# A change to a kernel

A Trainium2 kernel in raw Bass. Each change is traced through the code before it is run; then its result is given, and at the end why.

## The inputs

The reference program's inputs, by name, type and shape:

~~~text
x: float32 [10000, 512]
src: int32 [2500]
dst: int32 [2500]
edge_attr_8: float32 [2500, 8]
edge_weight: float32 [2500]
node_vec: float32 [10000]
L0_gnn_ln_g: float32 [512]
L0_gnn_ln_b: float32 [512]
L0_gnn_Wq: float32 [512, 512]
L0_gnn_bq: float32 [512]
L0_gnn_Wk: float32 [512, 512]
L0_gnn_bk: float32 [512]
L0_gnn_Wv: float32 [512, 512]
L0_gnn_bv: float32 [512]
L0_gnn_W1: float32 [512, 512]
L0_gnn_b1: float32 [512]
L0_gnn_W2: float32 [512, 512]
L0_gnn_b2: float32 [512]
L1_gnn_W0_1: float32 [512, 512]
L1_gnn_W1_1: float32 [512, 512]
L1_gnn_b1: float32 [512]
L1_gnn_W0_2: float32 [512, 512]
L1_gnn_W1_2: float32 [512, 512]
L1_gnn_b2: float32 [512]
~~~

## The kernel

This version passes the check below. Parts that the changes do not touch are left out, as marked.

~~~python
from contextlib import ExitStack
import concourse.bass as bass
from concourse import mybir
ALU = mybir.AluOpType
ACT = mybir.ActivationFunctionType
AX = mybir.AxisListType
F32 = mybir.dt.float32
F32R = mybir.dt.float32r
BF16 = mybir.dt.bfloat16
I32 = mybir.dt.int32
P = 128
D = 512
KC = D // P
H = 8
HD = D // H
T = 125
EPS = 1e-5
FAR = 1000000
GAP = -3.0e38
WS = D
SRC, DST, EW, RANKB, DIAG = WS + H, WS + H + 1, WS + H + 2, WS + H + 3, WS + H + 4
ROW = DIAG + 4
FIELDS = ROW - WS
class Tile:
    def __init__(self, turn, c, unroll, count):
        self.turn, self.c, self.unroll, self.count = turn, c, unroll, count
        self.t = c if turn is None else turn * unroll + c
    def later(self, k):
        return Tile(self.turn, self.c + k, self.unroll, self.count)
    def buf(self, m=2):
        return self.c % m
    def use(self, m=2):
        return self.c // m if self.turn is None else self.turn * (self.unroll // m) + self.c // m
    def early(self, k):
        return self.turn is None and self.c < k
    def exists(self):
        return self.turn is not None or 0 <= self.c < self.count
def tiles(eng, step, count, unroll=2, before=0, after=0):
    for c in range(-before, unroll):
        step(Tile(None, c, unroll, count))
    with eng.Fori(1, count // unroll - 1) as turn:
        for c in range(unroll):
            step(Tile(turn, c, unroll, count))
    for c in range(count - unroll, count + after):
        step(Tile(None, c, unroll, count))
def steps_ahead(step, first, end, count, unroll):
    for c in range(first, end):
        step(Tile(None, c, unroll, count))
def at(part, a):
    if a.exists():
        part(a)
def alone(eng):
    eng.nop(nofuse=True)
def build(nc, x, src, dst, attr, ew, node_vec, ln_g, ln_b, wq, bq, wk, bk, wv, bv, w1, b1, w2, b2,
          w01, w11, gb1, w02, w12g, gb2, out):
    N = x.shape[0]
    E = src.shape[0]
    NT, ET = N // T, E // T
    SCALE = HD ** -0.5
    CENTRE = N * E // 2
    def dram(name, shape, dt):
        return nc.dram_tensor(name, shape, dt, kind="Internal").ap()
    by_src = dram("by_src", (E, ROW), F32)
    x_by_src = dram("x_by_src", (E, D), F32)
    by_dst = dram("by_dst", (E + 1, 4), F32)
    x_new = dram("x_new", (E, D), F32)
    z_rows = dram("z_rows", (E, D), F32)
    z2_rows = dram("z2_rows", (E, D), F32)
    neigh = dram("neigh", (E, 2 * D), F32)
    neigh1 = dram("neigh1", (E, D), F32)
    slot_src = dram("slot_src", (N, 1), I32)
    slot_dst = dram("slot_dst", (N, 1), I32)
    src_col = src.rearrange("(p t) -> p t", p=T)
    dst_col = dst.rearrange("(p t) -> p t", p=T)
    ew_col = ew.rearrange("(p t) -> p t", p=T)
    vec_rows = node_vec.rearrange("(n o) -> n o", o=1)
    whole = ExitStack()
    def holder(stack):
        def sb(name, shape, dt=F32):
            return stack.enter_context(nc.sbuf_tensor(name, shape, dt))
        def ps(name, shape=(P, D)):
            return stack.enter_context(nc.psum_tensor(name, list(shape), F32))
        return sb, ps
    part_sems = []
    def sem(name):
        part_sems.append(nc.alloc_semaphore(name))
        return part_sems[-1]
    def end_part():
        nc.clear_and_free_semaphores(part_sems)
        nc.all_engine_barrier()
        part_sems.clear()
    def sems(name, n=2):
        return [sem(f"{name}_buf{i}") for i in range(n)]
    def weight_rows(w):
        return w.rearrange("(k p) n -> p k n", p=P)
    def columns(v):
        return v.rearrange("(k p) -> p k", p=P)
    def row_for_all(v, n=T):
        return v.rearrange("(o d) -> o d", o=1).to_broadcast([n, v.shape[0]])
    def chunks(a):
        return a.rearrange("p (k c) -> p k c", k=KC)[:, :, 0:T]
    def transpose_tile(bank, rows, ident):
        for k in range(KC):
            last = nc.tensor.transpose(bank[:, P * k:P * k + T], rows[:, P * k:P * (k + 1)], ident[0:T, 0:T])
        return last
    def product(bank, hi, lo, w):
        w_hi, w_lo = w
        n = 0
        for k in range(KC):
            for a, b in ((hi, w_hi), (hi, w_lo), (lo, w_hi)):
                last = nc.tensor.matmul(bank[0:T, :], a[:, k, 0:T], b[:, k, :], start=(n == 0), stop=(n == 3 * KC - 1))
                n += 1
        return last
    whole.enter_context(nc.allow_non_contiguous_dma(reason="small columns"))
    with whole:
        sb, _ = holder(whole)
        ident = sb("ident", [P, P])
        eps = sb("eps", [P, 3])
        conv2_w = [sb(f"w_slot0_{p}", [P, KC, D], F32R) for p in ("hi", "lo")]
        dense2_w = [sb(f"w_slot1_{p}", [P, KC, D], F32R) for p in ("hi", "lo")]
        q_w, k_w = conv2_w, dense2_w
        attn_w = [sb(f"w_attn_{p}", [P, KC, D], F32R) for p in ("hi", "lo")]
        dense1_w = [sb(f"w_dense1_{p}", [P, KC, D], F32R) for p in ("hi", "lo")]
        conv1_w = [sb(f"w_conv1_{p}", [P, KC, D], F32R) for p in ("hi", "lo")]
        half_c = sb("half_c", [T, D])
        neigh_b = sb("neigh_b", [T, 2 * D])
        with ExitStack() as ph:
            sb, ps = holder(ph)
            v_w = [sb(f"w_v_{p}", [P, KC, D], F32R) for p in ("hi", "lo")]
            q_bias, k_bias, v_bias = (sb(f"{n}_bias", [T, D]) for n in "qkv")
            edge_i = sb("edge_i", [T, 2, ET], I32)
            edge_f = sb("edge_f", [T, 3, ET])
            attr_s = sb("attr_s", [T, ET, H])
            key_row = sb("key_row", [T, 2, E])
            key_col = sb("key_col", [T, 2, ET])
            sums = sb("sums", [T, 2, ET])
            with ExitStack() as ph0:
                sb0, ps0 = holder(ph0)
                stage = [sb0(f"stage{i}", [P, KC, D]) for i in range(2)]
                gain = sb0("gain", [P, KC])
                shift = sb0("shift", [P, KC])
                node_row = sb0("node_row", [T, E], I32)
                number = sb0("number", [T, E], I32)
                number_c = sb0("number_c", [T, ET], I32)
                far = sb0("far", [T, NT], I32)
                sentinel = sb0("sentinel", [1, 4])
                bias_ps = [ps0(f"bias_ps{i}") for i in range(2)]
# ... lines 148 to 156 left out
                def _(sp):
                    sp.dma_start(gain[:, :], columns(ln_g)).then_inc(small_in, 16)
                    sp.dma_start(shift[:, :], columns(ln_b)).then_inc(small_in, 16)
                    for i, w in enumerate((wq, wk, wv)):
                        if i >= 2:
                            sp.wait_ge(w_done, i - 1)
                            sp.wait_ge(bias_mm, i - 1)
                        sp.dma_start(stage[i % 2][:, :, :], weight_rows(w)).then_inc(w_in[i % 2], 16)
                    sp.wait_ge(made, 4)
                    sp.dma_start(slot_src.rearrange("(p t) o -> p (t o)", p=T), far[:, :]).then_inc(far_out, 16)
                    sp.dma_start(slot_dst.rearrange("(p t) o -> p (t o)", p=T), far[:, :]).then_inc(far_out, 16)
                    sp.dma_start(by_dst[E:E + 1, :], sentinel[:, :]).then_inc(far_out, 16)
                    sp.wait_ge(far_out, 48)
                @block.scalar
                def _(act):
                    act.dma_start(node_row[:, :], row_for_all(src)).then_inc(rows_in, 16)
                    act.dma_start(edge_i[:, 0, :], src_col).then_inc(small_in, 16)
                    act.dma_start(edge_i[:, 1, :], dst_col).then_inc(small_in, 16)
                    act.dma_start(edge_f[:, 2, :], ew_col).then_inc(small_in, 16)
                    act.dma_start(attr_s[:, :, :], attr.rearrange("(p t) h -> p t h", p=T)).then_inc(small_in, 16)
                    for b, v in ((q_bias, bq), (k_bias, bk), (v_bias, bv)):
                        act.dma_start(b[:, :], row_for_all(v)).then_inc(bias_in, 16)
                    act.wait_ge(keys_done, 1)
                    act.dma_start(node_row[:, :], row_for_all(dst)).then_inc(rows_in, 16)
                    act.wait_ge(small_in, 96)
                    for i, w in enumerate((q_w, k_w, v_w)):
                        act.wait_ge(w_in[i % 2], 16 * (i // 2 + 1))
                        for k in range(KC):
                            last = nc.scalar.activation(w[0][:, k, :], stage[i % 2][:, k, :], ACT.Copy, scale=gain[:, k:k + 1])
                        last.then_inc(w_high, 1)
                @block.gpsimd
                def _(pool):
                    nc.gpsimd.memset(ident[:, :], 0.0).then_inc(ident0, 1)
                    nc.gpsimd.iota(number[:, :], [[1, E]], base=-CENTRE, channel_multiplier=0).then_inc(made, 1)
                    nc.gpsimd.iota(number_c[:, :], [[1, ET]], base=-CENTRE, channel_multiplier=ET).then_inc(made, 1)
                    nc.gpsimd.iota(far[:, :], [[0, NT]], base=FAR, channel_multiplier=0).then_inc(made, 1)
                    nc.gpsimd.memset(sentinel[:, :], -1.0).then_inc(made, 1)
                    pool.wait_ge(ident0, 1)
                    nc.gpsimd.affine_select(out=ident[:, :], in_=ident[:, :], compare_op=ALU.not_equal, fill=1.0,
                                            base=0, pattern=[[-1, P]], channel_multiplier=1).then_inc(ident1, 1)
# ... lines 197 to 226 left out
                def _(pe):
                    pe.wait_ge(small_in, 96)
                    for i in range(3):
                        pe.wait_ge(w_in[i % 2], 16 * (i // 2 + 1))
                        if i >= 2:
                            pe.wait_ge(bias_done, i - 1)
                        for k in range(KC):
                            last = nc.tensor.matmul(bias_ps[i % 2][0:T, :], shift[:, k:k + 1].to_broadcast([P, T]),
                                                    stage[i % 2][:, k, :], start=(k == 0), stop=(k == KC - 1))
                        last.then_inc(bias_mm, 1)
            end_part()
            with ExitStack() as ph1:
# ... lines 239 to 264 left out
                UN = 4
                block = ph1.enter_context(nc.Block())
                @block.gpsimd
                def _(pool):
# ... lines 269 to 308 left out
                    def step(a):
                        at(multiply, a.later(-1))
                        at(fetch, a.later(4))
                        at(send_x, a.later(2))
                        at(send_row, a.later(-1))
                    tiles(pool, step, ET, UN, before=4, after=1)
                    for b4 in range(4):
                        pool.wait_ge(sent_row[b4], 16 * (ET // 4))
                        pool.wait_ge(sent_x[b4], 16 * (ET // 4))
                @block.scalar
                def _(act):
# ... lines 320 to 338 left out
                    def rank_src(a):
                        rank(a, 0)
                    def rank_dst(a):
                        rank(a, 1)
                    def step(a):
                        at(deviation, a.later(3))
                        at(rank_src, a.later(2))
                        at(high, a.later(1))
                        at(rank_dst, a.later(2))
                    tiles(act, step, ET, UN, before=3)
                @block.vector
                def _(dve):
# ... lines 351 to 427 left out
                    def step(a):
                        at(v_rows, a.later(-1))
                        at(stats, a.later(3))
                        at(scores, a.later(-1))
                        at(moments, a.later(3))
                        at(norm, a.later(2))
                        at(weigh, a.later(-1))
                        at(q_rows, a)
                        at(keep_diag, a.later(3))
                        at(reciprocal, a.later(3))
                        at(place, a.later(2))
                        at(low, a.later(1))
                        at(k_rows, a)
                    tiles(dve, step, ET, UN, before=3, after=1)
                @block.tensor
                def _(pe):
                    def turn(a):
                        b = a.buf()
                        pe.wait_ge(p_xh, a.t + 1)
                        if not a.early(1):
                            pe.wait_ge(p_lo, a.t)
                        for j in range(2):
                            last = transpose_tile(tp[j], xh[j][b], ident)
                        last.then_inc(p_t, 1)
                    def project(a, n):
                        b = a.buf()
                        side, w, free = ((0, q_w, p_q), (1, k_w, p_k), (1, v_w, p_v))[n]
                        pe.wait_ge(p_lo, a.t + 1)
                        if not a.early(2):
                            pe.wait_ge(free, a.t - 1)
                        product(qkv[n][b], hi[side][b], lo[side][b], w).then_inc(p_mm[n], 1)
                    def step(a):
                        if a.exists():
                            project(a, 0)
                        at(turn, a.later(1))
                        if a.exists():
                            project(a, 1)
                            project(a, 2)
                    tiles(pe, step, ET, UN, before=1)
        end_part()
        by_dst_s = whole.enter_context(nc.sbuf_tensor("by_dst_s", [T, ET, 4], F32))
        near = whole.enter_context(nc.sbuf_tensor("src_fields", [T, ET, FIELDS], F32))
        place_i = whole.enter_context(nc.sbuf_tensor("place_i", [T, 4, ET], I32))
        PLACE, SLOT, RB, SRCI = range(4)
        rec_den = whole.enter_context(nc.sbuf_tensor("rec_den", [T, ET, H], F32))
        e_col = whole.enter_context(nc.sbuf_tensor("e_col", [T, ET, H], F32))
        prev_key = whole.enter_context(nc.sbuf_tensor("prev_key", [T, ET + 1], F32))
        last_row = whole.enter_context(nc.sbuf_tensor("last_row", [T, 1], F32))
        with ExitStack() as ph:
            sb, ps = holder(ph)
            R = H + 1
            QT = 4
            NB = ET // QT
# ... lines 481 to 508 left out
            def _(sp):
                sp.dma_start(near[:, :, :], by_src[:, WS:ROW].rearrange("(t p) f -> p t f", p=T)).then_inc(s_in, 16)
                sp.dma_start(b1_col[:, :], columns(b1)).then_inc(s_small, 16)
                sp.dma_start(stage[0][:, :, :], weight_rows(w2)).then_inc(s_w_in[0], 16)
                sp.dma_start(half_c[:, :], row_for_all(b2)).then_inc(s_bias, 16)
                sp.dma_start(neigh_b[:, 0:D], row_for_all(gb1)).then_inc(s_bias, 16)
                sp.dma_start(neigh_b[:, D:2 * D], row_for_all(gb2)).then_inc(s_bias, 16)
                sp.dma_start(w1_rows[:, :, :], weight_rows(w1)).then_inc(s_w1_in, 16)
                for i in range(1, len(loads)):
                    if i >= 4:
                        sp.wait_ge(s_lo, i - 3)
                        sp.wait_ge(s_cmm, 1)
                    sp.dma_start(stage[i % 4][:, :, :], weight_rows(loads[i][0])).then_inc(s_w_in[i % 4], 16)
            @block.gpsimd
            def _(pool):
                nc.gpsimd.iota(place_i[:, PLACE, :], [[T, ET]], base=0, channel_multiplier=1).then_inc(s_pos, 1)
                nc.gpsimd.memset(last_row[:, :], 0.0).then_inc(s_pos, 1)
                pool.wait_ge(s_pos, 2)
                nc.gpsimd.affine_select(out=last_row[:, :], in_=last_row[:, :], compare_op=ALU.not_equal, fill=1.0,
                                        base=-(T - 1), pattern=[[0, 1]], channel_multiplier=1).then_inc(s_pos, 1)
                for i, (_, w) in enumerate(loads):
                    pool.wait_ge(s_hi, i + 1)
                    for k in range(KC):
                        last = nc.gpsimd.tensor_tensor(w[1][:, k, :], stage[i % 4][:, k, :], w[0][:, k, :].bitcast(F32), ALU.subtract)
                    last.then_inc(s_lo, 1)
# ... lines 534 to 545 left out
                def high_w12(m):
                    act.wait_ge(s_w12, m + 1)
                    nc.scalar.activation(attn_w[0][:, m, :], two[:, :], ACT.Copy).then_inc(s_w12h, 1)
# ... lines 549 to 569 left out
                def low_w12(m):
                    dve.wait_ge(s_w12h, m + 1)
                    nc.vector.tensor_tensor(attn_w[1][:, m, :], two[:, :], attn_w[0][:, m, :].bitcast(F32), ALU.subtract).then_inc(s_w12l, 1)
# ... lines 573 to 632 left out
            def _(pe):
                def wide_at(t):
                    return banks[0:R, t // QT, (t % QT) * T:(t % QT + 1) * T]
                pe.wait_ge(s_in, 16)
                for t in range(ET):
# ... lines 638 to 690 left out
        dfield = whole.enter_context(nc.sbuf_tensor("dfield", [T, ET, 4], F32))
        dprev = whole.enter_context(nc.sbuf_tensor("dprev", [T, ET + 1], F32))
        dnext = whole.enter_context(nc.sbuf_tensor("dnext", [T, ET], F32))
        dplace = whole.enter_context(nc.sbuf_tensor("dplace", [T, 3, ET], I32))
        in_place = whole.enter_context(nc.sbuf_tensor("in_place", [T, ET], I32))
        hidden_parts = ExitStack()
        m_all = hidden_parts.enter_context(nc.sbuf_tensor("m_all", [T, ET, D], F32))
        with ExitStack() as ph:
# ... lines 699 to 727 left out
            UN = 4
            block = ph.enter_context(nc.Block())
            @block.sync
            def _(sp):
                def load_v(a):
                    b = a.buf()
                    if not a.early(2):
                        sp.wait_ge(a_wv, a.t - 1)
                    sp.dma_start(vrow[b][:, :], by_src[bass.ds(a.t * T, T), 0:D]).then_inc(a_v[b], 16)
                def load_x(a):
                    b = a.buf()
                    if not a.early(2):
                        sp.wait_ge(a_u, a.t - 1)
                    sp.dma_start(xrow[b][:, :], x_by_src[bass.ds(a.t * T, T), :]).then_inc(a_x[b], 16)
                def store_u(a):
                    b = a.buf()
                    sp.wait_ge(a_u, a.t + 1)
                    sp.dma_start(x_new[bass.ds(a.t * T, T), :], u[b][:, :]).then_inc(a_u_out[b], 16)
                def store_z(a):
                    b = a.buf()
                    sp.wait_ge(a_zcp, a.t + 1)
                    sp.dma_start(z_rows[bass.ds(a.t * T, T), :], z[b][:, :]).then_inc(a_z_out[b], 16)
                def step(a):
                    at(load_v, a.later(4))
                    at(store_z, a.later(-3))
                    at(load_x, a.later(1))
                    at(store_u, a.later(-1))
                tiles(sp, step, ET, UN, before=4, after=3)
                for b in range(2):
                    sp.wait_ge(a_u_out[b], 16 * (ET // 2))
                    sp.wait_ge(a_z_out[b], 16 * (ET // 2))
            @block.gpsimd
            def _(pool):
                bound = {"N": pool.to_reg(N - 1), "E": pool.to_reg(E - 1)}
                def step(a):
                    b, n = a.buf(), a.use()
                    if not a.early(2):
                        pool.wait_ge(a_slot[b], 16 * n)
                        pool.wait_ge(a_brow[b], 16 * n)
                    nc.gpsimd.tensor_copy(pidx[b][:, 0:3], place_i[:, 0:3, bass.ds(a.t, 1)].rearrange("p j o -> p (j o)"))
                    nc.gpsimd.tensor_copy(brow[b][:, :], by_dst_s[:, bass.ds(a.t, 1), :].rearrange("p o f -> p (o f)")).then_inc(a_idx, 1)
                    pool.wait_ge(a_idx, a.t + 1)
                    alone(pool)
                    pool.indirect_dma_start(by_dst, bass.IndirectOffsetOnAxis(ap=pidx[b][:, RB:RB + 1], axis=0), brow[b][:, :], None,
                                            bounds_check=bound["E"], oob_is_err=False).then_inc(a_brow[b], 16)
                    alone(pool)
                    pool.indirect_dma_start(slot_src, bass.IndirectOffsetOnAxis(ap=pidx[b][:, SLOT:SLOT + 1], axis=0),
                                            pidx[b][:, PLACE:PLACE + 1], None,
                                            bounds_check=bound["N"], oob_is_err=False).then_inc(a_slot[b], 16)
                tiles(pool, step, ET)
                for b in range(2):
                    pool.wait_ge(a_slot[b], 16 * (ET // 2))
# ... lines 780 to 796 left out
                def send_slot(a):
# ... lines 798 to 803 left out
                    pool.indirect_dma_start(slot_dst, bass.IndirectOffsetOnAxis(ap=didx[b4][:, 0:1], axis=0), didx[b4][:, 1:2], None,
                                            bounds_check=bound["N"], oob_is_err=False).then_inc(a_dslot[b4], 16)
                tiles(pool, send_slot, ET, UN)
                for b4 in range(4):
                    pool.wait_ge(a_dslot[b4], 16 * (ET // 4))
# ... lines 809 to 821 left out
                def look_and_keep(a):
                    at(look, a)
                    at(keep, a.later(-3))
                tiles(pool, look_and_keep, ET, UN, after=3)
            @block.scalar
            def _(act):
                def now(a):
                    if not a.early(2):
                        act.wait_ge(a_key, a.t - 1)
                    nc.scalar.copy(key_now[a.buf()][:, :], near[:, bass.ds(a.t, 1), SRC - WS:SRC - WS + 1].rearrange("p o f -> p (o f)"))\
                        .then_inc(a_now, 1)
# ... lines 833 to 873 left out
                def step(a):
                    at(high_x, a.later(-1))
                    at(keep_z, a.later(-2))
                    at(now, a.later(4))
                    at(keep_total, a.later(2))
                    at(high_v, a.later(1))
                    at(deviation, a)
                    at(norm, a)
                    at(keep_m, a.later(-1))
                tiles(act, step, ET, UN, before=4, after=2)
            @block.vector
            def _(dve):
# ... lines 886 to 938 left out
                def step(a):
                    at(low_x, a.later(-1))
                    at(values, a.later(1))
                    at(prepare, a.later(3))
                    at(add, a)
                    at(low_v, a.later(1))
                    at(scale, a)
                tiles(dve, step, ET, UN, before=3, after=1)
            @block.tensor
            def _(pe):
                def keys(a):
                    b = a.buf()
                    if not a.early(1):
                        pe.wait_ge(a_m, a.t)
                    pe.wait_ge(a_now, a.t + 1)
                    nc.tensor.transpose(keys_ps[0:T, 0:T], key_now[b][:, :].to_broadcast([T, T]), ident[0:T, 0:T])\
                        .then_inc(a_key, 1)
                def sums_of(a):
                    b = a.buf()
                    pe.wait_ge(a_m, a.t + 1)
                    pe.wait_ge(a_wv, a.t + 1)
                    if not a.early(2):
                        pe.wait_ge(a_tot, a.t - 1)
                    nc.tensor.matmul(sum_ps[b][0:T, :], match[b][:, 0, :], wvs[b][:, :], start=True, stop=False)
                    if a.early(1):
                        pe.wait_ge(a_zero, 1)
                    else:
                        pe.wait_ge(a_tot, a.t)
                    nc.tensor.matmul(sum_ps[b][0:T, :], match[b][:, 1, :], total[1 - b][:, :], start=False, stop=True).then_inc(a_sum, 1)
                def attend(a):
                    b = a.buf()
                    pe.wait_ge(a_lv, a.t + 1)
                    if not a.early(1):
                        pe.wait_ge(a_u, a.t)
                    product(attn_ps, hi_v[b], lo_v[b], attn_w).then_inc(a_attn, 1)
                def turn_v(a):
                    b = a.buf()
                    pe.wait_ge(a_val, a.t + 1)
                    if not a.early(1):
                        pe.wait_ge(a_lv, a.t)
                    transpose_tile(tp_v, vals[b], ident).then_inc(a_tv, 1)
                def turn_x(a):
                    b = a.buf()
                    pe.wait_ge(a_x1, a.t + 1)
                    if not a.early(1):
                        pe.wait_ge(a_lx, a.t)
                    transpose_tile(tp_x, x1[b], ident).then_inc(a_tx, 1)
                def convolve_rows(a):
                    b = a.buf()
                    pe.wait_ge(a_lx, a.t + 1)
                    if not a.early(1):
                        pe.wait_ge(a_mcp, a.t)
                    product(m_ps, hi_x[b], lo_x[b], dense1_w).then_inc(a_mmm, 1)
                    if not a.early(1):
                        pe.wait_ge(a_zcp, a.t)
                    product(z_ps, hi_x[b], lo_x[b], conv1_w).then_inc(a_zmm, 1)
                def step(a):
                    at(keys, a.later(3))
                    at(sums_of, a.later(2))
                    at(attend, a)
                    at(turn_v, a.later(1))
                    at(convolve_rows, a.later(-1))
                    at(turn_x, a)
                tiles(pe, step, ET, UN, before=3, after=1)
        end_part()
        def sum_by_dst(first, nodes=None):
            c0 = 0 if first else D
            nm = "c1" if first else "c2"
            stores = 32 if first else 16
            with ExitStack() as ph:
                sb, ps = holder(ph)
                g = [sb(f"{nm}_g{b}", [T, D]) for b in range(4)]
                key_now = [sb(f"{nm}_key_now{b}", [T, 1]) for b in range(2)]
                match = [sb(f"{nm}_match{b}", [T, 2, T]) for b in range(4)]
                total = [sb(f"{nm}_total{b}", [T, D]) for b in range(2)]
                res = [sb(f"{nm}_res{b}", [T, D]) for b in range(4)]
                pidx = [sb(f"{nm}_idx{b}", [T, 1], I32) for b in range(4)]
                keys_ps = [ps(f"{nm}_keys{b}") for b in range(2)]
                sum_ps = [ps(f"{nm}_sum{b}") for b in range(4)]
                s_g, s_out = sems(f"{nm}_g", 4), sems(f"{nm}_out", 4)
                s_key, s_m, s_sum, s_tot, s_res, s_idx, s_zero, s_now = (
                    sem(f"{nm}_{n}") for n in ("key", "m", "sum", "tot", "res", "idx", "zero", "now"))
                UN = 4
                block = ph.enter_context(nc.Block())
                @block.sync
                def _(sp):
                    if nodes:
                        nodes[0](sp, 1)
                    def step(a):
                        b4 = a.buf(4)
                        sp.wait_ge(s_res, a.t + 1)
                        sp.dma_start(neigh[bass.ds(a.t * T, T), c0:c0 + D], res[b4][:, :]).then_inc(s_out[b4], 16)
                        if first:
                            sp.dma_start(neigh1[bass.ds(a.t * T, T), :], res[b4][:, :]).then_inc(s_out[b4], 16)
                    tiles(sp, step, ET, UN)
                    if nodes:
                        nodes[0](sp, 2)
                    for b4 in range(4):
                        sp.wait_ge(s_out[b4], stores * (ET // 4))
                @block.gpsimd
                def _(pool):
                    bound = {"N": pool.to_reg(N - 1), "E": pool.to_reg(E - 1)}
                    def step(a):
                        b4, n = a.buf(4), a.use(4)
                        if not a.early(4):
                            pool.wait_ge(s_sum, a.t - 3)
                            pool.wait_ge(s_g[b4], 16 * n)
                        nc.gpsimd.tensor_copy(pidx[b4][:, :], dplace[:, 2, bass.ds(a.t, 1)]).then_inc(s_idx, 1)
                        pool.wait_ge(s_idx, a.t + 1)
                        alone(pool)
                        pool.indirect_dma_start(g[b4][:, :], None, z_rows if first else z2_rows,
                                                bass.IndirectOffsetOnAxis(ap=pidx[b4][:, 0:1], axis=0),
                                                bounds_check=bound["E"], oob_is_err=False).then_inc(s_g[b4], 16)
                    tiles(pool, step, ET, UN)
                    if nodes:
                        nodes[1](pool, 1)
                @block.scalar
                def _(act):
                    def now(a):
                        if not a.early(2):
                            act.wait_ge(s_key, a.t - 1)
                        nc.scalar.copy(key_now[a.buf()][:, :], dfield[:, bass.ds(a.t, 1), 0:1].rearrange("p o f -> p (o f)")).then_inc(s_now, 1)
                    def keep_total(a):
                        b, b4 = a.buf(), a.buf(4)
                        act.wait_ge(s_sum, a.t + 1)
                        nc.scalar.activation(total[b][:, :], sum_ps[b4][0:T, :], ACT.Copy).then_inc(s_tot, 1)
                    def step(a):
                        at(keep_total, a)
                        at(now, a.later(4))
                    tiles(act, step, ET, UN, before=4)
                    if nodes:
                        nodes[2](act, 1)
                @block.vector
                def _(dve):
                    nc.vector.memset(total[1][:, :], 0.0).then_inc(s_zero, 1)
                    def prepare(a):
                        b, b4 = a.buf(), a.buf(4)
                        dve.wait_ge(s_key, a.t + 1)
                        if not a.early(4):
                            dve.wait_ge(s_sum, a.t - 3)
                        nc.vector.tensor_scalar(match[b4][:, 0, :], keys_ps[b][0:T, 0:T],
                                                dfield[:, bass.ds(a.t, 1), 0:1].rearrange("p o f -> p (o f)"),
                                                dfield[:, bass.ds(a.t, 1), 1:2].rearrange("p o f -> p (o f)"), ALU.is_equal, ALU.mult)
                        nc.vector.tensor_scalar(match[b4][:, 1, :], keys_ps[b][0:T, 0:T],
                                                dprev[:, bass.ds(a.t, 1)], None, ALU.is_equal).then_inc(s_m, 1)
                    def add_bias(a):
                        b4, n = a.buf(4), a.use(4)
                        dve.wait_ge(s_tot, a.t + 1)
                        if not a.early(4):
                            dve.wait_ge(s_out[b4], stores * n)
                        nc.vector.scalar_tensor_tensor(res[b4][:, :], sum_ps[b4][0:T, :], 1.0 if first else 1.0 / 3.0, neigh_b[:, c0:c0 + D],
                                                       ALU.mult, ALU.add).then_inc(s_res, 1)
                    def step(a):
                        at(prepare, a.later(3))
                        at(add_bias, a)
                    tiles(dve, step, ET, UN, before=3)
                    if nodes:
                        nodes[3](dve, 1)
                @block.tensor
                def _(pe):
                    def keys(a):
                        b = a.buf()
                        if not a.early(2):
                            pe.wait_ge(s_m, a.t - 1)
                        pe.wait_ge(s_now, a.t + 1)
                        nc.tensor.transpose(keys_ps[b][0:T, 0:T], key_now[b][:, :].to_broadcast([T, T]), ident[0:T, 0:T]).then_inc(s_key, 1)
                    def own_sums(a):
                        b4, n = a.buf(4), a.use(4)
                        pe.wait_ge(s_m, a.t + 1)
                        pe.wait_ge(s_g[b4], 16 * n + 16)
                        if not a.early(4):
                            pe.wait_ge(s_res, a.t - 3)
                        nc.tensor.matmul(sum_ps[b4][0:T, :], match[b4][:, 0, :], g[b4][:, :], start=True, stop=False)
                    def carried(a):
                        b, b4 = a.buf(), a.buf(4)
                        if a.early(1):
                            pe.wait_ge(s_zero, 1)
                        else:
                            pe.wait_ge(s_tot, a.t)
                        nc.tensor.matmul(sum_ps[b4][0:T, :], match[b4][:, 1, :], total[1 - b][:, :],
                                         start=False, stop=True).then_inc(s_sum, 1)
                    def step(a):
                        at(carried, a)
                        at(own_sums, a.later(2))
                        at(keys, a.later(4))
                    tiles(pe, step, ET, UN, before=4)
                    if nodes:
                        nodes[4](pe, 1)
        sum_by_dst(True)
        end_part()
        with ExitStack() as ph:
            sb, ps = holder(ph)
            hi = [sb(f"h_hi{b}", [P, KC, P], F32R) for b in range(2)]
            lo = [sb(f"h_lo{b}", [P, KC, P], F32R) for b in range(2)]
            nb = [sb(f"h_nb{b}", [T, D]) for b in range(4)]
            pre = [sb(f"h_pre{b}", [T, D]) for b in range(2)]
            z = [sb(f"h_z{b}", [T, D]) for b in range(2)]
            pidx = [sb(f"h_idx{b}", [T, 1], I32) for b in range(4)]
            tp = [ps(f"h_tp{b}") for b in range(2)]
            out_ps = [ps(f"h_out{b}") for b in range(2)]
            h_nb, h_store = sems("h_nb", 4), sems("h_store")
            h_idx, h_fill, h_t, h_hi, h_lo, h_mm, h_pre, h_z = (sem(f"h_{n}") for n in ("idx", "fill", "t", "hi", "lo", "mm", "pre", "z"))
            UN = 4
            block = ph.enter_context(nc.Block())
            @block.sync
            def _(sp):
                def step(a):
                    b = a.buf()
                    sp.wait_ge(h_z, a.t + 1)
                    sp.dma_start(z2_rows[bass.ds(a.t * T, T), :], z[b][:, :]).then_inc(h_store[b], 16)
                tiles(sp, step, ET)
                for b in range(2):
                    sp.wait_ge(h_store[b], 16 * (ET // 2))
            @block.gpsimd
            def _(pool):
                bound = {"N": pool.to_reg(N - 1), "E": pool.to_reg(E - 1)}
                def fetch(a):
                    b4, n = a.buf(4), a.use(4)
                    if not a.early(4):
                        pool.wait_ge(h_nb[b4], 16 * n)
                    nc.gpsimd.tensor_copy(pidx[b4][:, :], in_place[:, bass.ds(a.t, 1)]).then_inc(h_idx, 1)
                    pool.wait_ge(h_idx, a.t + 1)
                    pool.wait_ge(h_fill, a.t + 1)
                    alone(pool)
                    pool.indirect_dma_start(nb[b4][:, :], None, neigh1, bass.IndirectOffsetOnAxis(ap=pidx[b4][:, 0:1], axis=0),
                                            bounds_check=bound["E"], oob_is_err=False).then_inc(h_nb[b4], 16)
                tiles(pool, fetch, ET, UN)
            @block.scalar
            def _(act):
                def fill(a):
                    b4 = a.buf(4)
                    if not a.early(4):
                        act.wait_ge(h_pre, a.t - 3)
                    nc.scalar.activation(nb[b4][:, :], neigh_b[:, 0:D], ACT.Copy).then_inc(h_fill, 1)
                def high(a):
                    b = a.buf()
                    act.wait_ge(h_t, a.t + 1)
                    if not a.early(2):
                        act.wait_ge(h_mm, a.t - 1)
                    nc.scalar.activation(hi[b][:, :, 0:T], chunks(tp[b][:, :]), ACT.Relu).then_inc(h_hi, 1)
                def keep(a):
                    b, n = a.buf(), a.use()
                    act.wait_ge(h_mm, a.t + 1)
                    if not a.early(2):
                        act.wait_ge(h_store[b], 16 * n)
                    nc.scalar.activation(z[b][:, :], out_ps[b][0:T, :], ACT.Copy).then_inc(h_z, 1)
                def step(a):
                    at(fill, a.later(3))
                    at(high, a)
                    at(keep, a.later(-1))
                tiles(act, step, ET, UN, before=3, after=1)
            @block.vector
            def _(dve):
                def add(a):
                    b, b4, n = a.buf(), a.buf(4), a.use(4)
                    dve.wait_ge(h_nb[b4], 16 * n + 16)
                    if not a.early(2):
                        dve.wait_ge(h_t, a.t - 1)
                    nc.vector.tensor_tensor(pre[b][:, :], m_all[:, bass.ds(a.t, 1), :].rearrange("p o d -> p (o d)"), nb[b4][:, :], ALU.add)\
                        .then_inc(h_pre, 1)
                def low(a):
                    b = a.buf()
                    dve.wait_ge(h_hi, a.t + 1)
                    nc.vector.scalar_tensor_tensor(lo[b][:, :, 0:T], chunks(tp[b][:, :]), 0.0, hi[b][:, :, 0:T].bitcast(F32),
                                                   ALU.max, ALU.subtract).then_inc(h_lo, 1)
                def step(a):
                    at(add, a.later(1))
                    at(low, a)
                tiles(dve, step, ET, UN, before=1)
            @block.tensor
            def _(pe):
                def turn(a):
                    b = a.buf()
                    pe.wait_ge(h_pre, a.t + 1)
                    if not a.early(2):
                        pe.wait_ge(h_lo, a.t - 1)
                    transpose_tile(tp[b], pre[b], ident).then_inc(h_t, 1)
                def project(a):
                    b = a.buf()
                    pe.wait_ge(h_lo, a.t + 1)
                    if not a.early(2):
                        pe.wait_ge(h_z, a.t - 1)
                    product(out_ps[b], hi[b], lo[b], conv2_w).then_inc(h_mm, 1)
                def step(a):
                    at(turn, a)
                    at(project, a.later(-1))
                tiles(pe, step, ET, UN, after=1)
        end_part()
        hidden_parts.close()
        with ExitStack() as ph:
            sb, ps = holder(ph)
            slots = sb("slots", [T, 2, NT], I32)
            diag = sb("diag", [T, 2, NT])
            xb = [sb(f"xb{b}", [T, D]) for b in range(4)]
            nb = [sb(f"nb{b}", [T, 2 * D]) for b in range(4)]
            pidx = [sb(f"n_idx{b}", [T, 2], I32) for b in range(8)]
            y = [sb(f"n_y{b}", [T, D]) for b in range(2)]
            x1 = [sb(f"n_x1_{b}", [T, D]) for b in range(8)]
            st, mv, rs = ([[sb(f"n_{n}{j}_{b}", [T, s]) for b in range(2)] for j in range(2)]
                          for n, s in (("st", 6), ("mv", 2), ("rs", 3)))
            hi1, lo1, hi2, lo2 = ([sb(f"n_{n}_{b}", [P, KC, P], F32R) for b in range(2)] for n in ("hi1", "lo1", "hi2", "lo2"))
            h1 = [sb(f"n_h1_{b}", [T, D]) for b in range(2)]
            h2 = [sb(f"n_h2_{b}", [T, D]) for b in range(2)]
            s2 = [sb(f"n_s{b}", [T, D]) for b in range(2)]
            res = [sb(f"n_res{b}", [T, D]) for b in range(2)]
            tp1 = [ps(f"n_tp1_{b}") for b in range(2)]
            n_in, n_u, n_nb = sems("n_in", 4), sems("n_u", 4), sems("n_nb", 4)
            n_store = sems("n_store")
            n_small, n_third, n_fill, n_idx = sem("n_small"), sem("n_third"), sem("n_fill"), sem("n_idx")
            (n_y, n_st1, n_ag1, n_dev1, n_rec1, n_off1, n_x1, n_t1, n_hi1, n_lo1, n_mm1, n_h1, n_t2, n_hi2, n_lo2, n_mm2,
             n_h2, n_s, n_st2, n_ag2, n_dev2, n_rec2, n_off2, n_res) = (
                sem(f"n_{n}") for n in ("y", "st1", "ag1", "dev1", "rec1", "off1", "x1", "t1", "hi1", "lo1", "mm1", "h1", "t2", "hi2",
                                        "lo2", "mm2", "h2", "s", "st2", "ag2", "dev2", "rec2", "off2", "res"))
            part_sems.clear()
            UN = 8
            def tile_rows(table, a):
                return table.rearrange("(p t) d -> p t d", p=T)[:, bass.ds(a.t, 1), :].rearrange("p o d -> p (o d)")
            def nodes_sync(sp, ahead):
                def load(a):
                    b4 = a.buf(4)
                    if not a.early(4):
                        sp.wait_ge(n_y, a.t - 3)
                    sp.dma_start(xb[b4][:, :], tile_rows(x, a)).then_inc(n_in[b4], 16)
                def store(a):
                    b = a.buf()
                    sp.wait_ge(n_res, a.t + 1)
                    sp.dma_start(tile_rows(out, a), res[b][:, :]).then_inc(n_store[b], 16)
                def step(a):
                    at(load, a.later(6))
                    at(store, a.later(-3))
                if ahead == 1:
                    sp.dma_start(slots[:, 0, :], slot_src.rearrange("(p t) o -> p (t o)", p=T)).then_inc(n_small, 16)
                    sp.dma_start(slots[:, 1, :], slot_dst.rearrange("(p t) o -> p (t o)", p=T)).then_inc(n_small, 16)
                    sp.dma_start(diag[:, 0, :], node_vec.rearrange("(p t) -> p t", p=T)).then_inc(n_small, 16)
                    steps_ahead(step, -6, -2, NT, UN)
                    return
                if ahead == 2:
                    steps_ahead(step, -2, 0, NT, UN)
                    return
                tiles(sp, step, NT, UN, after=3)
                for b in range(2):
                    sp.wait_ge(n_store[b], 16 * (NT // 2))
            def nodes_gpsimd(pool, ahead):
                bound = {"N": pool.to_reg(N - 1), "E": pool.to_reg(E - 1)}
                if ahead:
                    pool.wait_ge(n_small, 48)
                def fetch_x(a):
                    n, b4, b8 = a.use(4), a.buf(4), a.buf(8)
                    if not a.early(8):
                        pool.wait_ge(n_u[b4], 16 * n - 16)
                        pool.wait_ge(n_nb[b4], 16 * n - 16)
                    nc.gpsimd.tensor_copy(pidx[b8][:, :], slots[:, :, bass.ds(a.t, 1)].rearrange("p j o -> p (j o)")).then_inc(n_idx, 1)
                    pool.wait_ge(n_idx, a.t + 1)
                    pool.wait_ge(n_in[b4], 16 * n + 16)
                    alone(pool)
                    pool.indirect_dma_start(xb[b4][:, :], None, x_new, bass.IndirectOffsetOnAxis(ap=pidx[b8][:, 0:1], axis=0),
                                            bounds_check=bound["E"], oob_is_err=False).then_inc(n_u[b4], 16)
                def fetch_nb(a):
                    b4, b8 = a.buf(4), a.buf(8)
                    pool.wait_ge(n_fill, a.t + 1)
                    alone(pool)
                    pool.indirect_dma_start(nb[b4][:, :], None, neigh, bass.IndirectOffsetOnAxis(ap=pidx[b8][:, 1:2], axis=0),
                                            bounds_check=bound["E"], oob_is_err=False).then_inc(n_nb[b4], 16)
                def add(a):
                    b, n, b4 = a.buf(), a.use(4), a.buf(4)
                    pool.wait_ge(n_u[b4], 16 * n + 16)
                    if not a.early(2):
                        pool.wait_ge(n_x1, a.t - 1)
                    nc.gpsimd.tensor_tensor(y[b][:, :], xb[b4][:, :], half_c[:, :], ALU.add).then_inc(n_y, 1)
                def step(a):
                    at(fetch_x, a.later(5))
                    at(add, a.later(4))
                    at(fetch_nb, a.later(1))
                if ahead:
                    steps_ahead(step, -5, -1, NT, UN)
                    return
                tiles(pool, step, NT, UN, before=1)
            def nodes_scalar(act, ahead):
                def dev1(a):
                    b = a.buf()
                    act.wait_ge(n_ag1, a.t + 1)
                    if not a.early(2):
                        act.wait_ge(n_rec1, a.t - 1)
                    nc.scalar.activation(rs[0][b][:, 0:1], mv[0][b][:, 1:2], ACT.Sqrt, bias=eps[0:T, 1:2]).then_inc(n_dev1, 1)
                def norm1(a):
                    b, b8 = a.buf(), a.buf(8)
                    act.wait_ge(n_off1, a.t + 1)
                    if not a.early(8):
                        act.wait_ge(n_s, a.t - 7)
                    nc.scalar.activation(x1[b8][:, :], y[b][:, :], ACT.Identity, scale=rs[0][b][:, 1:2], bias=rs[0][b][:, 2:3])\
                        .then_inc(n_x1, 1)
                def fill(a):
                    b4 = a.buf(4)
                    if not a.early(4):
                        act.wait_ge(n_h2, a.t - 3)
                    nc.scalar.activation(nb[b4][:, :], neigh_b[:, :], ACT.Copy).then_inc(n_fill, 1)
                def high1(a):
                    b = a.buf()
                    act.wait_ge(n_t1, a.t + 1)
                    if not a.early(2):
                        act.wait_ge(n_mm1, a.t - 1)
                    nc.scalar.activation(hi1[b][:, :, 0:T], chunks(tp1[b][:, :]), ACT.Copy).then_inc(n_hi1, 1)
                def high2(a):
                    b = a.buf()
                    act.wait_ge(n_t2, a.t + 1)
                    if not a.early(2):
                        act.wait_ge(n_mm2, a.t - 1)
                    nc.scalar.activation(hi2[b][:, :, 0:T], chunks(tp2[b][:, :]), ACT.Relu).then_inc(n_hi2, 1)
                def dev2(a):
                    b = a.buf()
                    act.wait_ge(n_ag2, a.t + 1)
                    if not a.early(2):
                        act.wait_ge(n_rec2, a.t - 1)
                    nc.scalar.activation(rs[1][b][:, 0:1], mv[1][b][:, 1:2], ACT.Sqrt, bias=eps[0:T, 2:3]).then_inc(n_dev2, 1)
                def finish(a):
                    b, n = a.buf(), a.use()
                    act.wait_ge(n_off2, a.t + 1)
                    if not a.early(2):
                        act.wait_ge(n_store[b], 16 * n)
                    nc.scalar.activation(res[b][:, :], s2[b][:, :], ACT.Identity, scale=rs[1][b][:, 1:2], bias=rs[1][b][:, 2:3])\
                        .then_inc(n_res, 1)
                def step(a):
                    at(fill, a.later(1))
                    at(dev1, a.later(3))
                    at(dev2, a.later(-3))
                    at(high1, a.later(2))
                    at(high2, a.later(-1))
                    at(norm1, a.later(3))
                    at(finish, a.later(-3))
                if ahead:
                    steps_ahead(step, -3, 0, NT, UN)
                    return
                tiles(act, step, NT, UN, after=3)
            def nodes_vector(dve, ahead):
                def stats1(a):
                    b = a.buf()
                    dve.wait_ge(n_y, a.t + 1)
                    nc.vector.bn_stats(st[0][b][:, :], y[b][:, :]).then_inc(n_st1, 1)
                def moments1(a):
                    b = a.buf()
                    dve.wait_ge(n_st1, a.t + 1)
                    alone(dve)
                    nc.vector.bn_aggr(mv[0][b][:, :], st[0][b][:, :]).then_inc(n_ag1, 1)
                def scale1(a):
                    b = a.buf()
                    dve.wait_ge(n_dev1, a.t + 1)
                    if not a.early(2):
                        dve.wait_ge(n_x1, a.t - 1)
                    nc.vector.reciprocal(rs[0][b][:, 1:2], rs[0][b][:, 0:1]).then_inc(n_rec1, 1)
                def offset1(a):
                    b = a.buf()
                    dve.wait_ge(n_rec1, a.t + 1)
                    nc.vector.tensor_scalar(rs[0][b][:, 2:3], mv[0][b][:, 0:1], rs[0][b][:, 1:2], -1.0, ALU.mult, ALU.mult)\
                        .then_inc(n_off1, 1)
                def low1(a):
                    b = a.buf()
                    dve.wait_ge(n_hi1, a.t + 1)
                    nc.vector.tensor_tensor(lo1[b][:, :, 0:T], chunks(tp1[b][:, :]), hi1[b][:, :, 0:T].bitcast(F32), ALU.subtract)\
                        .then_inc(n_lo1, 1)
                def hidden(a):
                    b, b4 = a.buf(), a.buf(4)
                    dve.wait_ge(n_mm1, a.t + 1)
                    dve.wait_ge(n_nb[b4], 16 * a.use(4) + 16)
                    if not a.early(2):
                        dve.wait_ge(n_t2, a.t - 1)
                    nc.vector.scalar_tensor_tensor(h1[b][:, :], mm1[b][0:T, :], diag[:, 0, bass.ds(a.t, 1)], nb[b4][:, 0:D],
                                                   ALU.mult, ALU.add).then_inc(n_h1, 1)
                def low2(a):
                    b = a.buf()
                    dve.wait_ge(n_hi2, a.t + 1)
                    nc.vector.scalar_tensor_tensor(lo2[b][:, :, 0:T], chunks(tp2[b][:, :]), 0.0, hi2[b][:, :, 0:T].bitcast(F32),
                                                   ALU.max, ALU.subtract).then_inc(n_lo2, 1)
                def hidden2(a):
                    b, b4 = a.buf(), a.buf(4)
                    dve.wait_ge(n_mm2, a.t + 1)
                    nc.vector.scalar_tensor_tensor(h2[b][:, :], mm2[b][0:T, :], diag[:, 1, bass.ds(a.t, 1)], nb[b4][:, D:2 * D],
                                                   ALU.mult, ALU.add).then_inc(n_h2, 1)
                def sum2(a):
                    b, b8 = a.buf(), a.buf(8)
                    dve.wait_ge(n_h2, a.t + 1)
# ... lines 1419 to 1441 left out
                def step(a):
                    at(hidden2, a.later(-3))
                    at(stats1, a.later(3))
                    at(sum2, a.later(-3))
                    at(moments1, a.later(3))
                    at(stats2, a.later(-3))
                    at(hidden, a)
                    at(moments2, a.later(-3))
                    at(scale1, a.later(3))
                    at(low1, a.later(2))
                    at(offset1, a.later(3))
                    at(scale2, a.later(-3))
                    at(low2, a.later(-1))
                    at(offset2, a.later(-3))
                if ahead:
                    dve.wait_ge(n_small, 48)
                    nc.vector.tensor_scalar(diag[:, 1, :], diag[:, 0, :], 1.0 / 3.0, None, ALU.mult).then_inc(n_third, 1)
                    dve.wait_ge(n_third, 1)
                    steps_ahead(step, -3, 0, NT, UN)
                    return
                tiles(dve, step, NT, UN, after=3)
            def nodes_tensor(pe, ahead):
                def turn1(a):
                    b = a.buf()
# ... lines 1466 to 1487 left out
                def step(a):
                    at(dense1, a)
                    at(turn1, a.later(2))
                    at(turn2, a.later(-1))
                    at(dense2, a.later(-2))
                if ahead:
                    steps_ahead(step, -2, 0, NT, UN)
                    return
                tiles(pe, step, NT, UN, after=2)
            sum_by_dst(False, (nodes_sync, nodes_gpsimd, nodes_scalar, nodes_vector, nodes_tensor))
            end_part()
# ... lines 1499 to 1501 left out
            def _(sp):
                nodes_sync(sp, 0)
            @block.gpsimd
            def _(pool):
                nodes_gpsimd(pool, 0)
            @block.scalar
            def _(act):
                nodes_scalar(act, 0)
            @block.vector
            def _(dve):
                nodes_vector(dve, 0)
            @block.tensor
            def _(pe):
                nodes_tensor(pe, 0)
_INS = ['x', 'src', 'dst', 'edge_attr_8', 'edge_weight', 'node_vec',
# ... lines 1517 to 1519 left out
def kernel(**inputs):
# ... lines 1521 to 1526 left out
    for name in _INS:
        a = _np.ascontiguousarray(inputs[name])
        arrays[f"in_{name}"] = a
        args.append(nc.dram_tensor(f"in_{name}", a.shape, _mybir.dt.from_np(a.dtype), kind="ExternalInput").ap())
    shape = inputs['x'].shape
    args.append(nc.dram_tensor("out_0", shape, _mybir.dt.float32, kind="ExternalOutput").ap())
    build(nc, *args)
    r = _run(nc, [arrays], core_ids=[0])
    return r.results[0]["out_0"]
~~~

## The check

Each version is built for the chip and then run in the instruction-level simulator with its race detector on. The run must end, and the outputs must be finite and agree with the reference within bounds. A version can fail by a data race, a semaphore race, a deadlock, NaN or inf, wrong values, a read of memory that it has not written, or a refusal by the build. The simulator fills memory that was never written with NaN and refuses most reads of bytes that still belong to an earlier tile.

## Change 1, to the kernel above

~~~diff
--- before.py
+++ after.py
@@ -35,8 +35,8 @@
         return self.turn is None and self.c < k
     def exists(self):
         return self.turn is not None or 0 <= self.c < self.count
-def tiles(eng, step, count, unroll=2, before=0, after=0):
-    for c in range(-before, unroll):
+def tiles(eng, step, count, unroll=2, before=0, after=0, skip=0):
+    for c in range(skip - before, unroll):
         step(Tile(None, c, unroll, count))
     with eng.Fori(1, count // unroll - 1) as turn:
         for c in range(unroll):
@@ -1049,9 +1049,10 @@
                         pool.indirect_dma_start(g[b4][:, :], None, z_rows if first else z2_rows,
                                                 bass.IndirectOffsetOnAxis(ap=pidx[b4][:, 0:1], axis=0),
                                                 bounds_check=bound["E"], oob_is_err=False).then_inc(s_g[b4], 16)
-                    tiles(pool, step, ET, UN)
+                    steps_ahead(step, 0, 4, ET, UN)
                     if nodes:
                         nodes[1](pool, 1)
+                    tiles(pool, step, ET, UN, skip=4)
                 @block.scalar
                 def _(act):
                     def now(a):
~~~

### Trace

1. The diff, in order.
   - Hunk 1: `tiles` gains `skip=0`. The first range becomes `range(skip - before, unroll)`; the `Fori` and the tail are untouched.
   - Hunk 2, the Pool body in `sum_by_dst`: `tiles(pool, step, ET, UN)` is split into `steps_ahead(step, 0, 4, ET, UN)`, then `nodes[1](pool, 1)` when `nodes` is set, then `tiles(pool, step, ET, UN, skip=4)`. It touches g, pidx, s_idx, s_g and s_sum of the gather, and through `nodes_gpsimd` n_small, n_in, n_idx, n_u, n_y, n_x1, xb, y, slots and its own pidx.

2. Hunk 1: do other callers move? With `skip=0`, `range(skip - before, unroll)` is `range(-before, unroll)`, as before. That closes it.

3. Hunk 2, tile coverage. `steps_ahead(step, 0, 4, ...)` makes `Tile(None, c)` for c = 0..3. Then `range(4 - 0, 4)` is empty, `Fori(1, ET // 4 - 1)` starts at t = 4, and the tail does the last four. Each tile runs once. Waits for t = 0..3 vanish by `early(4)`; at t = 4, `use(4)` = 1, so the waits are s_sum >= 1 and s_g[0] >= 16, and s_idx goes to 5. The counts hold.

4. First call, `sum_by_dst(True)`: `nodes` is None, so Pool runs the same instructions in the same order as before. Nothing changes there.

5. Second call, `nodes[1]` is `nodes_gpsimd(pool, 1)`. It begins with `pool.wait_ge(n_small, 48)`. Could that hang? SP calls `nodes[0](sp, 1)` before its own tiles; that issues three DMAs on n_small, 3 x 16 = 48, with no wait in front. It also runs `steps_ahead(step, -6, -2, ...)`: c = -6..-3 gives load(0)..load(3), all `early(4)`, so n_in[0..3] reach 16 each. Both waits are met without the gather.

6. Pool's ahead steps, c = -5, -4, -3, -2 from `steps_ahead(step, -5, -1, NT, UN)`:
   - c = -5: fetch_x(0); add(-1) and fetch_nb(-4) do not exist.
   - c = -4: fetch_x(1), add(0); fetch_nb(-3) does not exist.
   - c = -3: fetch_x(2), add(1).
   - c = -2: fetch_x(3), add(2); fetch_nb(-1) does not exist.
   
   fetch_x(0..3) wait for n_idx = t + 1 (own tensor_copy) and n_in[b4] >= 16, both met. add(0) and add(1) wait on n_u[0], n_u[1] >= 16 only. `add` is printed whole here.

7. add(2): `if not a.early(2): pool.wait_ge(n_x1, a.t - 1)` with c = 2. `early(2)` is 2 < 2, false, so the wait is n_x1 >= 1. Who increments n_x1? Only `norm1` on ACT, `.then_inc(n_x1, 1)`. norm1(0) runs at c = -3 of `nodes_scalar(act, 1)`, through `at(norm1, a.later(3))`. Where does ACT call it? `tiles(act, step, ET, UN, before=4)` comes first, then `nodes[2](act, 1)`. So n_x1 stays 0 until ACT has finished every `keep_total`.

8. Can ACT finish with Pool stopped at add(2)? keep_total(4) waits s_sum >= 5. That increment is carried(4) on PE, behind own_sums(4) in PE's queue, which waits `pe.wait_ge(s_g[b4], 16 * n + 16)` with b4 = 0, n = 1: s_g[0] >= 32. Pool has issued gathers 0..3 only, so each s_g is 16. Gather 4 is in the `Fori` of `tiles(pool, ..., skip=4)`, after add(2). PE's order makes it earlier still: step c = 2 issues carried(2), then own_sums(4), so PE stops after carried(2) with s_sum = 3, and keep_total(3) stalls ACT.

9. Could ET be 4, leaving no gather behind? With UN = 4 the prologue does 0..3 and the tail starts at `count - unroll`; ET = 4 would repeat tiles 0..3, so the passing code has ET at least 8. Gather 4 exists.

10. Other escapes: DVE's norm inputs also sit after its tiles, since `nodes[3](dve, 1)` follows `tiles(dve, ...)`, and norm1 waits n_off1 from there. Before the change the node steps followed all the gathers, so ACT, DVE and PE could drain the sums while Pool waited at add(2). The cycle is Pool add(2) -> ACT norm1(0) -> ACT keep_total(3) -> PE carried(3) behind own_sums(4) -> Pool gather 4.

11. Anything met earlier? The new xb accesses are ordered: load then n_in, fetch_x then n_u, then add. y[0] and y[1] are first written here. x_new was stored and waited for in an earlier part, `sp.wait_ge(a_u_out[b], 16 * (ET // 2))`. The second `to_reg` pair was already in the same Pool body. No race or refusal shows up. `nodes_tensor` is partly left out, but it too is called after PE's tiles and cannot increment n_x1 earlier.

12. Weighing: the cycle of step 10 depends on no timing; Pool's in-order stream always reaches add(2) before gather 4. A hang is expected in the second sum, ahead of any output being written.

Verdict before the run: it deadlocks (chance of passing: 2 in 100).

### Result

The version deadlocked.

~~~text
DeadlockException: Deadlock detected!
simulate(): machine quiescent with 8 timeline(s) still parked — deadlock:
  Core 0: PE waits for PL, PL waits for ACT, ACT waits for PE.
  The program has branches, so an instruction said to be still to come may never run.
  Core 0: PE is stuck at I-6536 (EventSemaphore, just before kernel.py:1112): c2_g_buf0 (Sem142) is 16 and must be >= 32. PL I-6117 (DMACopy, kernel.py:1049) would add 16, but comes 9 instructions after I-6092, where PL is stuck; 1 more instruction would add to it.
  Core 0: PL is stuck at I-6092 (TensorTensor, kernel.py:1308): n_x1 (Sem124) is 0 and must be >= 1. ACT I-6288 (Activation, kernel.py:1329) would add 1, but comes 26 instructions after I-6211, where ACT is stuck; 23 more instructions would add to it.
  Core 0: ACT is stuck at I-6211 (Activation, kernel.py:1065): c2_sum (Sem152) is 3 and must be >= 4. PE I-6542 (Matmult, kernel.py:1119) would add 1, but comes 4 instructions after I-6536, where PE is stuck; 8 more instructions would add to it.
  Core 0: DVE is stuck at I-6333 (EventSemaphore, just before kernel.py:1080): c2_key (Sem150) is 6 and must be >= 7. PE I-6540 (Matmult, kernel.py:1105) would add 1, but comes 3 instructions after I-6536, where PE is stuck; 5 more instructions would add to it.
  Core 0: SP is stuck at I-5965 (DMACopy, kernel.py:1030): c2_res (Sem154) is 3 and must be >= 4. DVE I-6337 (TensorScalarPtr, kernel.py:1090) would add 1, but comes 3 instructions after I-6333, where DVE is stuck; 8 more instructio
~~~

## Trying a fix

Steps 7, 8 and 10 found this cycle: PL in add(2) has n_x1 0 of 1, ACT in keep_total(3) has c2_sum 3 of 4, and PE in own_sums(4) has c2_g_buf0 16 of 32. Only Pool's c = -2 step must move back behind the gathers.

~~~diff
--- before.py
+++ after.py
@@ -1054,4 +1054,6 @@
                         nodes[1](pool, 1)
                     tiles(pool, step, ET, UN, skip=4)
+                    if nodes:
+                        nodes[1](pool, 2)
                 @block.scalar
                 def _(act):
@@ -1312,5 +1314,6 @@
                     at(fetch_nb, a.later(1))
                 if ahead:
-                    steps_ahead(step, -5, -1, NT, UN)
+                    first, end = (-5, -2) if ahead == 1 else (-2, -1)
+                    steps_ahead(step, first, end, NT, UN)
                     return
                 tiles(pool, step, NT, UN, before=1)
~~~

Before gather 4, Pool now issues only fetch_x(0..2), add(0) and add(1), whose waits need n_small, n_in, n_idx and n_u, none behind a sum. fetch_x(3) and add(2) follow the last gather, as before the change. Each still runs once, so n_idx, n_u and n_y keep their counts. The repeated n_small wait is already met. A third pair of to_reg values in one Pool body is a small new risk. Chance of passing: 93 in 100.

The patched version passed the check.

The passing run confirms that the early steps now complete in the simulator; the patched version was not run on a chip. The patch cures the fault, since add(2) again follows every gather. "Only Pool's c = -2 step must move back" is too wide: add(2) alone waits on n_x1. fetch_x(3) waits only on n_idx and n_in[3], so its early start is given up without need. No other printed place needs mending.

## Why change 1 failed

The rule comes from the code and the message: a wait must not precede, on its queue, work that its own increment needs. Before the change, all gathers preceded the node steps. A chip would hang too (not run): the Trainium skill's PSUM page makes the ScalarE and GpSimd queues strict FIFO and keeps matmuls in program order.

The trace in hindsight. Steps 7 and 8 decided it, and they hold. Step 8 opens with keep_total(4), then narrows within the step to keep_total(3), which is the wait reported. Step 11 touches `nodes_tensor`, partly left out, but rests only on its printed place after PE's tiles. Its finding that the new xb accesses are ordered is not settled by the stopped run, which issued accesses up to fetch_x(3) but ended in the deadlock; the patched version, which keeps fetch_x(0) to fetch_x(2), add(0) and add(1) early, supports it for those in the simulator.

To carry over. When work is hoisted ahead of a loop on one in-order queue, follow each wait in it to its incrementing engine, and check that this engine does not first need, directly or through other engines, something the hoisting queue issues later. Do it for every hoisted tile, since `early(2)` spared add(0) and add(1) but not add(2).
